# A change to a kernel

A Trainium2 kernel in raw Bass. Each change is traced through the code before it is run; then its result is given, and at the end why.

## The inputs

The reference program's inputs, by name, type and shape:

~~~text
L0_attn_src: float32 [4, 1024, 128]
L0_attn_ln1_g: float32 [128]
L0_attn_ln1_b: float32 [128]
L0_attn_ln2_g: float32 [128]
L0_attn_ln2_b: float32 [128]
L0_attn_W1: float32 [128, 512]
L0_attn_b1: float32 [512]
L0_attn_W2: float32 [512, 128]
L0_attn_b2: float32 [128]
L0_ffn_gate_w: float32 [8, 128]
L0_ffn_w1: float32 [8, 512, 128]
L0_ffn_b1: float32 [8, 512]
L0_ffn_w2: float32 [8, 128, 512]
L0_ffn_b2: float32 [8, 128]
L0_ffn_sw1: float32 [512, 128]
L0_ffn_sb1: float32 [512]
L0_ffn_sw2: float32 [128, 512]
L0_ffn_sb2: float32 [128]
L0_c: float32 [4, 128]
L0_wmod: float32 [128, 768]
~~~

## The kernel

This version passes the check below. Parts that the changes do not touch are left out, as marked.

~~~python
from contextlib import ExitStack
import concourse.bass as bass
from concourse import mybir
F32 = mybir.dt.float32
F16 = mybir.dt.float16
U8 = mybir.dt.uint8
BF16 = mybir.dt.bfloat16
I32 = mybir.dt.int32
ALU = mybir.AluOpType
ACT = mybir.ActivationFunctionType
AX = mybir.AxisListType
P = 128
D = 128
F = 512
B = 4
S = 1024
NT = 32
NU = 8
# ... lines 19 to 25 stand in the diff
NTL = 2 * NT * P // TOKS + 7
SHARED = NX - 1
# ... lines 28 to 42 left out
def steps(at, period=8, count=NU, late=None, later=0):
    out = {}
    for u in range(count):
# ... lines 46 to 52 stand in the diff
FF_1, FF_1B = steps(17, late="ff_1"), steps(19, late="ff_1b")
FF_R, FF_RB = steps(18, late="ff_r"), steps(20, late="ff_rb")
FF_2 = steps(21, late="ff_2")
LN3_A, LN3_N, LN3_B = steps(23, late="ln3_a"), steps(25, late="ln3_n"), steps(26, late="ln3_b")
LN4_A, LN4_N, LN4_B = steps(27, late="ln4_a"), steps(29, late="ln4_n"), steps(30, late="ln4_b")
PAYLOAD, H2_T = steps(32, late="payload"), steps(34, late="h2_T")
GATE, ROUTE_A, ROUTE_X = steps(35, late="gate"), steps(36, late="route_a"), steps(37, late="route_x")
# ... lines 60 to 68 left out
def adaln_block_kernel(nc, src, c_t, wmod, ln1_g, ln1_b, ln2_g, ln2_b, aw1, ab1, aw2, ab2,
                       gate_t, w1_t, b1_t, w2_t, b2_r, out):
    ctx = ExitStack()
    with ctx:
        def sb(name, shape, dt=F32, stack=ctx):
            return stack.enter_context(nc.sbuf_tensor(name, shape, dt))
        def sem(name):
            return ctx.enter_context(nc.semaphore(name))
        V, A, T, G, Y = nc.vector, nc.scalar, nc.tensor, nc.gpsimd, nc.sync
        X = sb("X", [P, NT, D])
        H = sb("H", [P, NT, D])
        MOD = sb("MOD", [P, B, 7, D])
        SA, CA1, GA, SB, CB1, GB, BA = range(7)
        rows = sb("rows", [P, 4, D])
# ... lines 83 to 95 left out
        ones2 = sb("ones2", [P, P], F16)
        nidx = sb("nidx", [2, 1])
# ... lines 98 to 110 stand in the diff
        mhalf = sb("mhalf", [P, 4])
        nmean = sb("nmean", [P, NSC, 4])
        PAY = sb("PAY", [P, 2, 4, 2, ROW], I32)
        RT = sb("RT", [P, 2, 4, 5, 8])
# ... lines 115 to 123 left out
        codes = sb("codes", [P, 8])
        eoff = sb("eoff", [P, 8])
        lower = sb("lower", [P, P], BF16)
        onesb = sb("onesb", [P, P], BF16)
        xh = sb("xh", [P, F], F16)
# ... lines 129 to 132 left out
        ps = [ctx.enter_context(nc.psum_tensor(f"ps{i}", [P, 512], F32)) for i in range(8)]
        SM, ST, VO = ps[0:2], ps[2:4], ps[4]
# ... lines 135 to 141 left out
        wm = sb("wm", [P, 768], F32, misc0)
        b2row = sb("b2row", [2, NX + 1, D], F32, misc0)
# ... lines 144 to 162 stand in the diff
        i32f = sb("i32f", [P, 16])
        nti = sb("nti", [P, 8])
        tri = sb("tri", [1, 8, 8])
# ... lines 166 to 183 left out
        g32 = sb("g32", [P, NG, 4 * TOKS])
        gh = sb("gh", [P, NG, 4 * TOKS], F16)
# ... lines 186 to 199 stand in the diff
        d_xt = [sem(f"d_xt{i}") for i in range(NR)]
        d_xm = [sem(f"d_xm{i}") for i in range(NM)]
        d_y = [sem(f"d_y{i}") for i in range(NY)]
# ... lines 203 to 218 stand in the diff
        v_scaled = [sem(f"v_scaled{i}") for i in range(4)]
        v_shifted = [sem(f"v_shifted{i}") for i in range(4)]
        s_pool = sem("s_pool")
        p_split, p_xb, p_att, p_rest, p_tok = (
            sem(f"p_{n}") for n in "split xb att rest tok".split())
        p_rstd = [sem(f"p_rstd{i}") for i in range(4)]
        p_shifted = [sem(f"p_shifted{i}") for i in range(4)]
# ... lines 226 to 230 left out
        def unit(t, u):
            return t[:, 4 * u:4 * u + 4, :]
# ... lines 233 to 241 left out
        def bank(*use):
            return MISC[bank_of[use][0]]
        def full(*use):
            i, before = bank_of[use]
            return m_full[i], before + 1
        def freed(*use):
            i, before = bank_of[use]
# ... lines 249 to 256 stand in the diff
        w2f = w2c[:].rearrange("p e j h d -> p (e j h d)").bitcast(U8)
        b2f = b2s[:].rearrange("p e d -> p (e d)").bitcast(U8)
        b1f = b1c[:].rearrange("p e j -> p (e j)")
        def turned(u):
            return unit(H, u).rearrange("p t d -> p (t d)").bitcast(F16).rearrange("p (h n) -> p h n", h=2)
# ... lines 262 to 265 left out
        def tensor_program():
# ... lines 267 to 274 left out
            def take(*use):
                ring.append(ring.pop(0))
# ... lines 277 to 355 stand in the diff
                    t = T.transpose(bk[:, 128 * j:128 * j + 128], view[:, j, :], ident[:])
                fill(t, name, u)
            def layer1(name, u, j, w1, xhi, xlo):
                bk = take(name, u, j)
                cs = slice(128 * j, 128 * j + 128)
# ... lines 361 to 363 left out
            def layer2(name, u, rh, rl, w2, brow):
                bk = take(name, u)
# ... lines 366 to 375 left out
            def modulate(b):
                for hlf in range(2):
                    bk = take("mod", b, hlf)
# ... lines 379 to 385 left out
            def first_layer(q, xhi, xlo, weights):
                for half in range(2):
                    bk = hold(4 + 2 * (q % 2) + half, ("first", q, half))
# ... lines 389 to 395 left out
            def second_layer(q, weights, bias):
                bk = take("second", q)
# ... lines 398 to 427 left out
            def expert_second(q):
                e = T.snap(columns.pop(q - NSH) * 2)
                second_layer(q, lambda j: [w2f[:, 4 * D * j + 2 * D * hl:][:, bass.ds(e, 2 * D)].bitcast(F16)
                                           for hl in range(2)], b2f[:, bass.ds(e >> 3, 2 * D)].bitcast(F16))
            for k in range(FIRST, LAST + 1):
                if k == ALIAS:
                    ring.insert(0, 3)
                if 0 <= k < 64:
# ... lines 436 to 444 stand in the diff
                        T.wait_ge(c_made, MADE["gt"])
                    T.wait_ge(*freed("h2T", u))
                    for t in range(4):
                        o = bk[:, 8 * t:8 * t + 8]
# ... lines 449 to 452 left out
                    fill(t, "gate", u)
                if k == -20:
# ... lines 455 to 468 stand in the diff
                    T.wait_ge(p_shifted[0], u + 1)
                    transposed("hT", u, unit(H, u))
                for u in X1_T.get(k, ()):
                    if norm_on_scalar(u):
                        T.wait_ge(p_shifted[1], u + 1)
                    else:
                        T.wait_ge(v_shifted[1], u - NU + 3)
# ... lines 476 to 495 left out
                for u in H2_T.get(k, ()):
                    bk = take("h2T", u).bitcast(F16)
# ... lines 498 to 502 left out
                for u in ROUTE_P.get(k, ()):
                    s = u % 2
                    bk = take("rank", u)
# ... lines 506 to 517 left out
                if k == COUNTS:
                    bk = take("counts")
                    T.wait_ge(v_car, NU + 1)
                    fill(T.matmul(bk[:, 0:8], onesb[:], CARB[:], start=True, stop=True), "counts")
                for t in ATT_A.get(k, ()):
                    bk = take("att", t)
# ... lines 524 to 534 left out
        def scalar_program():
# ... lines 536 to 580 left out
            for k in range(FIRST, LAST + 1):
                if k == ALIAS:
                    A.wait_ge(p_att, NT)
                if 0 <= k < 64:
                    for hf in range(2):
                        A.wait_ge(s_st, 2 * k + hf + 1)
                        A.activation(PT[:, k % 2, hf, :], ST[hf][:], ACT.Exp).then_inc(a_exp, 1)
                if 1 <= k <= 64:
# ... lines 589 to 596 stand in the diff
                    A.activation(pieces[n][1], staged(n), ACT.Copy).then_inc(a_split, 1)
                if k == -21:
# ... lines 599 to 628 stand in the diff
                    for j in range(2):
# ... lines 630 to 633 left out
                for u in H2_T.get(k, ()):
                    A.wait_ge(*full("h2T", u))
# ... lines 636 to 657 left out
                for u in ROUTE_X.get(k, ()):
                    ex = RT[:, u % 2, :, 0, :]
# ... lines 660 to 668 left out
        def vector_program():
            count = 0
            def did(ins):
                nonlocal count
                count += 1
                ins.then_inc(s_dve, 1)
                return count
# ... lines 676 to 698 left out
            def rest(u, j):
# ... lines 700 to 710 left out
            def tile_send(q):
# ... lines 712 to 723 left out
                else:
# ... lines 725 to 727 left out
                    V.tensor_tensor(ysb[:, i % NY], y, XM[:, i, :, 0:1].bitcast(F32).broadcast_to([P, 2, D]),
                                    ALU.mult).then_inc(frees("second", q), 1)
            normed = {}
            wide = [P, 4, 8]
# ... lines 732 to 747 stand in the diff
                        V.wait_ge(d_max, 16 * n)
                    V.tensor_copy(nmT[:], bank("nm", n)[0:32, 0:64].bitcast(F16)).then_inc(frees("nm", n), 1)
                for u in LN1_D.get(k, ()):
                    low("hT", u, hTh[:, u % 2, :], hTl[:, u % 2, :])
# ... lines 752 to 768 left out
                for u in ROUTE_A.get(k, ()):
                    s = u % 2
                    ex, lg = RT[:, s, :, 0, :], RT[:, s, :, 4, :]
                    V.wait_ge(*full("gate", u))
                    V.tensor_copy(lg, bank("gate", u)[:, 0:32].rearrange("p (t e) -> p t e", e=8)).then_inc(
                        frees("gate", u), 1)
# ... lines 775 to 777 left out
                for u in ROUTE_C.get(k, ()):
# ... lines 779 to 786 left out
                    V.wait_ge(s_dve, did(V.tensor_reduce(SLF[:, s], OO[:, s], AX.X, ALU.add)))
# ... lines 788 to 790 left out
                    V.wait_ge(s_dve, did(V.tensor_reduce(gs8[:, s], MB[:, s].rearrange("p t e -> p e t"), AX.X, ALU.add)))
# ... lines 792 to 804 stand in the diff
                    V.wait_ge(c_made, MADE["iota"])
                    V.wait_ge(c_made, MADE["tri"])
                    V.tensor_copy(cnt[:], bank("counts")[:, 0:8]).then_inc(frees("counts"), 1)
                    V.wait_ge(*freed("counts"))
                    V.wait_ge(s_dve, did(V.tensor_tensor(padf[:], cnt[0:1], base[0:1], ALU.add)))
# ... lines 810 to 824 left out
                    V.wait_ge(s_dve, did(V.tensor_tensor(eidf[:], eidf[:], oct8[:].unsqueeze(1).broadcast_to([1, NW, 8]),
                                                         ALU.mult)))
                    V.wait_ge(s_dve, did(V.tensor_reduce(word[:], eidf[:], AX.X, ALU.add)))
                    V.tensor_copy(EID[:], word[:]).then_inc(v_eid, 1)
                    V.wait_ge(s_dve, did(V.tensor_tensor(gj[:], ge[:], jump[:].unsqueeze(1).broadcast_to(tw), ALU.mult)))
                    V.wait_ge(s_dve, did(V.tensor_reduce(sums[:, 1], gj[:], AX.X, ALU.add)))
# ... lines 831 to 841 stand in the diff
                for u in LN1_B.get(k, ()):
                    b = u // 2
                    V.wait_ge(s_dve, mod_done[b])
                    scaled(0, u, unit(H, u), bc(MOD[:, b, CA1, :])).then_inc(v_scaled[0], 1)
# ... lines 846 to 869 left out
                for u in ROUTE_B.get(k, ()):
                    s = u % 2
                    ex, eq, p2 = (RT[:, s, :, n, :] for n in range(3))
# ... lines 873 to 905 left out
                for b in GATES.get(k, ()):
# ... lines 907 to 914 left out
                    V.tensor_tensor(MOD[:, b, GA, :], MOD[:, b, GA, :], rows[:, 2, :], ALU.mult).then_inc(v_gate, 1)
                    V.wait_ge(v_gate, b + 1)
                if k == -21:
                    V.wait_ge(a_sig, 1)
                    V.wait_ge(s_dve, did(V.tensor_scalar(sE[:], sE[:], 1.0, None, ALU.add)))
                    V.wait_ge(s_dve, did(V.reciprocal(sE[:], sE[:])))
# ... lines 921 to 935 stand in the diff
                for u in LN2_N.get(k, ()):
                    if not norm_on_scalar(u):
                        normalise(1, 8 + u, u, unit(H, u), unit(H, u))
                for u in LN3_N.get(k, ()):
                    if not norm_on_scalar(u):
                        normalise(2, u, u, unit(H, u), unit(H, u))
# ... lines 942 to 955 stand in the diff
                q = tile_of(k, "send")
                if q is not None:
                    tile_send(q)
            for u in range(NU):
# ... lines 960 to 964 left out
        def gpsimd_program():
            count = 0
            def did(ins):
                nonlocal count
                count += 1
                ins.then_inc(s_pool, 1)
                return count
            def select(tile, cond, fill, base_, pattern, cm):
                return G.affine_select(out=tile, in_=tile, compare_op=cond, fill=fill, base=base_, pattern=pattern,
                                       channel_multiplier=cm)
            def zeros_then(t, value=0.0):
                G.wait_ge(s_pool, did(G.memset(t, value)))
            def diag(t, base_=0):
                return select(t, ALU.not_equal, 1.0, base_, [[-1, t.shape[-1]]], 1)
# ... lines 979 to 986 left out
            def rest(u, j):
# ... lines 988 to 994 left out
            for k in range(FIRST, LAST + 1):
                if k == ALIAS:
                    G.wait_ge(p_att, NT)
                for u in FF_R.get(k, ()):
                    if u < 6:
                        rest(u, 1)
                for u in FF_RB.get(k, ()):
                    if u < 6:
                        rest(u, 3)
# ... lines 1004 to 1009 stand in the diff
                    rstd(0, u, u)
                for u in LN1_B.get(k, ()):
                    G.wait_ge(v_scaled[0], u + 1)
                    G.tensor_tensor(unit(H, u), unit(H, u), bc(MOD[:, u // 2, SA, :]), ALU.add).then_inc(p_shifted[0], 1)
                for u in RESIDUAL.get(k, ()):
                    G.wait_ge(v_gate, u // 2 + 1)
# ... lines 1016 to 1028 left out
                for t in range(4):
                    for u in DISPATCH[t].get(k, ()):
                        if t == 0:
                            G.wait_ge(v_slots, u + 1)
                            G.wait_ge(a_pay, u + 1)
# ... lines 1034 to 1036 left out
                                rows_d, bass.IndirectOffsetOnAxis(ap=SL[:, u % 2, c, t:t + 1], axis=0),
                                PAY[:, u % 2, t, c, :], None).then_inc(d_sent[u % 2], 16)
# ... lines 1039 to 1084 stand in the diff
                           channel_multiplier=4).then_inc(c_made, 1)
                    for e in range(8):
                        G.memset(codes[:, e:e + 1], float(8 - e))
                        z = G.memset(eoff[:, e:e + 1], float(e * CAP))
                    z.then_inc(c_made, 1)
                    G.wait_ge(d_small, 112)
# ... lines 1091 to 1103 left out
                for u in PAYLOAD.get(k, ()):
# ... lines 1105 to 1110 left out
                    half = PAY[:, u % 2].bitcast(F16)
# ... lines 1112 to 1119 left out
        def sync_program():
# ... lines 1121 to 1137 left out
            Y.dma_start(ab1c[:], ab1).then_inc(d_small, 16)
            Y.dma_start(b1c[:], b1_t.rearrange("p (e j) -> p e j", j=4)).then_inc(d_small, 16)
            for i, v in enumerate((ln1_g, ln1_b)):
                Y.dma_start(rows[:, i, :], v.rearrange("(a n) -> a n", a=1).broadcast_to([P, D])).then_inc(d_small, 16)
            for k in range(FIRST, LAST + 1):
                if k == ALIAS:
# ... lines 1144 to 1168 stand in the diff
                    Y.dma_start(staged(n), pieces[n][0]).then_inc(d_stg[n % NSTG], 16)
                if k == 69:
                    Y.wait_ge(c_made, MADE["padr"])
# ... lines 1172 to 1201 left out
def kernel(**inputs):
# ... lines 1203 to 1209 left out
    b2 = np.concatenate([i["L0_ffn_b2"], i["L0_ffn_sb2"][None]])
# ... lines 1211 to 1231 left out
~~~

## The check

Each version is built for the chip and then run in the instruction-level simulator with its race detector on. The run must end, and the outputs must be finite and agree with the reference within bounds. A version can fail by a data race, a semaphore race, a deadlock, NaN or inf, wrong values, a read of memory that it has not written, or a refusal by the build. The simulator fills memory that was never written with NaN and refuses most reads of bytes that still belong to an earlier tile.

## Change 1, to the kernel above

~~~diff
--- before.py
+++ after.py
@@ -19,7 +19,6 @@
 NX = 9
 EPS = 1e-5
 BIG = -1e9
-KB = S + 64
 TOKS = 256
 CAP = NT * P + TOKS
 ROW = D + 2
@@ -46,7 +45,10 @@
         k = LATE[u][late] + later if late in LATE.get(u, ()) else at + period * u
         out.setdefault(k, []).append(u)
     return out
-QUERIES, MAX_A, MAX_B, MAX_C = (steps(k, 4, 16) for k in (-11, -5, -4, -3))
+KEYS, VALUES, MAX_A, MAX_B, MAX_C = (steps(k, 4, 16) for k in (-8, -5, -2, -2, -1))
+PAIRS = steps(-1, 2, NT)
+AHEAD = 6
+STATIC = {-20: 0, -15: 1, -11: 2}
 LN1_A, LN1_N, LN1_B, LN1_C, LN1_D, RESIDUAL = (steps(k) for k in (-22, -19, -18, -16, -15, 9))
 LN2_A, LN2_N, LN2_B = steps(12, late="ln2_a"), steps(13, late="ln2_n"), steps(14, late="ln2_b")
 X1_T, X1_LO = steps(15, late="x1_T"), steps(16, late="x1_lo")
@@ -98,13 +100,9 @@
         stg = sb("stg", [P, NSTG, F])
         ident = sb("ident", [P, P])
         id16 = sb("id16", [P, P], F16)
-        idb = sb("idb", [P, P], BF16)
-        i2 = sb("i2", [64, 32], F16)
-        qm3 = sb("qm3", [96, 3, 4])
-        qmask = sb("qmask", [96, 4])
-        d32 = sb("d32", [32, 4, 32], BF16)
-        smm = sb("smm", [32, 3, 96], BF16)
-        stm = sb("stm", [P, 3, F], BF16)
+        own = sb("own", [64, 64], F16)
+        far = sb("far", [64, P], F16)
+        edge = sb("edge", [P, 2, P], BF16)
         st6 = sb("st6", [P, NSC, 4, 6])
         mv = sb("mv", [P, NSC, 4, 2])
         vn = sb("vn", [P, NSC, 4, 2])
@@ -144,19 +142,19 @@
         b2hi = sb("b2hi", [2, NX + 1, D], F16, misc0)
         misc0.close()
         att = ExitStack()
-        QB = sb("QB", [P, 4, 4, 8, 128], F16, att)
-        KS = sb("KS", [P, 4, 2, KB], F16, att)
-        QS = sb("QS", [96, 4, F], F16, att)
         PT = sb("PT", [P, 2, 2, F], F32, att)
-        VP = sb("VP", [P, 2, 16, 32], F32, att)
         OS = sb("OS", [P, 2, 2, 2, 64], F32, att)
+        atile = sb("atile", [P, 2, D], F32, att)
+        mx = sb("mx", [P, 2, 4, 8], F32, att)
+        nm = sb("nm", [P, 8, 4], F16, att)
+        nmT = sb("nmT", [32, 128], F16, att)
+        rden = sb("rden", [P, 2, 8, 2], F32, att)
+        VW = sb("VW", [P, 2, 2, 2, D], F32, att)
+        VP = sb("VP", [P, 2, 2, 8, 48], F32, att)
         hTh = sb("hTh", [P, 2, F], F16, att)
         hTl = sb("hTl", [P, 2, F], F16, att)
-        mx = sb("mx", [P, 2, 8, 4], F32, att)
-        nm = sb("nm", [P, 4, 8], F16, att)
-        nmT = sb("nmT", [32, 128], F16, att)
-        rden = sb("rden", [P, 2, 16], F32, att)
-        atile = sb("atile", [P, 2, D], F32, att)
+        QB = sb("QB", [P, 3, 8, 4, 2, 64], F16, att)
+        KS = sb("KS", [P, 3, 2, 8, 256], F16, att)
         att.close()
         cnt = sb("cnt", [P, 8])
         t32 = sb("t32", [P, 8, 16])
@@ -186,14 +184,18 @@
         gl = sb("gl", [P, NG, 4 * TOKS], F16)
         ysb = sb("ysb", [P, NY, 2, D])
         YB = sb("YB", [P, NT, D])
-        scr = nc.dram_tensor("scr_heads", (NU, 2, P, F), F16, kind="Internal").ap()
+        keys_d = nc.dram_tensor("scr_keys", (3, 8, 2, 8, B * S), F16, kind="Internal").ap()
+        queries_d = nc.dram_tensor("scr_queries", (16, 3, 8, 2, 8, 256), F16, kind="Internal").ap()
+        values_d = nc.dram_tensor("scr_values", (B * S, D), F32, kind="Internal").ap()
         rows_d = nc.dram_tensor("scr_rows", (8 * CAP + TOKS, ROW), I32, kind="Internal").ap()
         back_d = nc.dram_tensor("scr_back", (2 * NT * P, D), F32, kind="Internal").ap()
         d_x = [sem(f"d_x{u}") for u in range(NU)]
-        d_ct, d_wm, d_rows, d_small, d_one = sem("d_ct"), sem("d_wm"), sem("d_rows"), sem("d_small"), sem("d_one")
+        d_ct, d_wm, d_rows, d_small = sem("d_ct"), sem("d_wm"), sem("d_rows"), sem("d_small")
         d_stg = [sem(f"d_stg{i}") for i in range(NSTG)]
         d_hT = sem("d_hT")
-        d_heads = sem("d_heads")
+        d_kept = sem("d_kept")
+        d_keys = [sem(f"d_keys{i}") for i in range(3)]
+        d_values = [sem(f"d_values{i}") for i in range(2)]
         d_max = sem("d_max")
         d_sent = [sem(f"d_sent{i}") for i in range(2)]
         d_pads, d_out = sem("d_pads"), sem("d_out")
@@ -203,16 +205,16 @@
         d_back = [sem(f"d_back{u}") for u in range(NU)]
         c_made = sem("c_made")
         MADE = {name: n + 1 for n, name in enumerate(
-            "half id nidx qm d32 smm vp one id16 idb i2 stm ones onesb lower tok codes gt iota tri padr".split())}
+            "half id nidx own far onesb edge vp id16 ones lower tok codes gt iota tri padr".split())}
         m_full = [sem(f"m_full{i}") for i in range(8)]
         m_free = [sem(f"m_free{i}") for i in range(8)]
         s_sm, s_st, s_vo = sem("s_sm"), sem("s_st"), sem("s_vo")
-        a_sig, a_b2, a_hi, a_split, a_exp, a_vp, a_os, a_pay, a_ex = (
-            sem(f"a_{n}") for n in "sig b2 hi split exp vp os pay ex".split())
+        a_sig, a_b2, a_hi, a_split, a_exp, a_vp, a_os, a_pay, a_ex, a_far = (
+            sem(f"a_{n}") for n in "sig b2 hi split exp vp os pay ex far".split())
         a_norm = [sem(f"a_norm{i}") for i in range(4)]
         s_dve = sem("s_dve")
-        v_sig, v_silu, v_b2, v_halo, v_mod, v_gate, v_qb, v_max, v_nm, v_rest, v_res = (
-            sem(f"v_{n}") for n in "sig silu b2 halo mod gate qb max nm rest res".split())
+        v_sig, v_silu, v_b2, v_own, v_mod, v_gate, v_max, v_nm, v_rest, v_res = (
+            sem(f"v_{n}") for n in "sig silu b2 own mod gate max nm rest res".split())
         v_lm, v_mb, v_slots, v_car, v_pad, v_eid, v_rwi, v_xT, v_g, v_y, v_out, v_x2 = (
             sem(f"v_{n}") for n in "lm mb slots car pad eid rwi xT g y out x2".split())
         v_seed = [sem(f"v_seed{i}") for i in range(4)]
@@ -249,8 +251,14 @@
             return m_free[i], before + 1
         def frees(*use):
             return m_free[bank_of[use][0]]
-        def vo_use(what, k):
-            return (1 if k == 0 else 2 * k) if what == "values" else min(2 * k + 3, 128)
+        def first_half(n):
+            return n % 4 == 0
+        def last_half(n):
+            return n % 4 == 3
+        def stored(n):
+            return n // 2 + (2 if n % 2 and not last_half(n) else 1)
+        def values_landed(n):
+            return 16 * sum(3 if first_half(i) or last_half(i) else 2 for i in range(n % 2, n + 1, 2))
         def norm_on_scalar(u):
             return u < NU - 2
         wflat1 = [w[:].rearrange("p e f -> p (e f)").bitcast(U8) for w in (w1h, w1l)]
@@ -277,79 +285,65 @@
                 return hold(ring[-1], use)
             def fill(ins, *use):
                 ins.then_inc(m_full[bank_of[use][0]], 1)
+            def window(k):
+                n, c = k // 4, k % 4
+                return lambda rows, g: KS[0:rows, n % 3, c % 2, g, P * (c // 2):P * (c // 2) + P]
+            def queries(k):
+                n, c = k // 4, k % 4
+                return lambda rows, g: QB[0:rows, n % 3, g, c].rearrange("p h q -> p (h q)")
+            def beyond(k):
+                return {0: 0, 15: 1}.get(k % 16)
             def scores(k):
-                n, j = k // 4, k % 4
-                b, jb = k // 16, k % 16
-                v = 1 if jb == 0 else 2 if jb == 15 else 0
-                if k == 0:
-                    T.wait_ge(c_made, MADE["stm"])
-                    T.wait_ge(c_made, MADE["idb"])
-                    T.wait_ge(d_one, 16)
-                if j == 0:
+                n, c = k // 4, k % 4
+                keys, query, v = window(k), queries(k), beyond(k)
+                if c == 0:
                     T.wait_ge(d_max, 16 * (n + 1))
                 for hf in range(2):
                     if k:
                         T.wait_ge(a_exp, 2 * (k - 1) + hf + 1)
-                    T.matmul(ST[hf][:], idb[:], stm[:, v, :], start=True, stop=False, skip_group_check=True)
-                    for gg in range(2):
-                        g = 2 * hf + gg
-                        t = T.matmul(ST[hf][:, 256 * gg:256 * gg + 256], KS[0:97, g, b % 2, 64 * jb:64 * jb + 128],
-                                     QB[0:97, n % 4, g, 2 * j:2 * j + 2, :].rearrange("p c x -> p (c x)"),
-                                     start=False, stop=(gg == 1), skip_group_check=True)
+                    if v is not None:
+                        T.matmul(ST[hf][:].rearrange("p (g x) -> p g x", x=P), edge[:, v],
+                                 onesb[:].unsqueeze(1).broadcast_to([P, 4, P]), start=True, stop=False,
+                                 skip_group_check=True)
+                    for gg in range(4):
+                        t = T.matmul(ST[hf][:, P * gg:P * gg + P], keys(121, 4 * hf + gg), query(121, 4 * hf + gg),
+                                     start=v is None, stop=True, skip_group_check=True)
                     t.then_inc(s_st, 1)
             def weigh(k):
                 T.wait_ge(a_exp, 2 * k + 2)
-                if k < 63:
-                    T.wait_ge(a_vp, k + 2)
-                else:
-                    T.wait_ge(a_os, k)
+                T.wait_ge(a_vp, k // 2 + 1)
+                if k >= 2:
+                    T.wait_ge(a_os, k - 1)
+                o = VO[:, P * (k % 2):P * (k % 2) + P]
                 for r in range(2):
                     for hh in range(2):
                         for j in range(4):
-                            h = 8 * r + 2 * j + hh
-                            g, hi = h // 4, h % 4
-                            p = PT[:, k % 2, g // 2, 256 * (g % 2):256 * (g % 2) + 256].rearrange(
-                                "p (c h q) -> p c h q", c=2, h=4)[:, :, hi, :]
-                            t = T.matmul(VO[32 * j:32 * j + 32, 64 * r:64 * r + 64].rearrange("p (c q) -> p c q", c=2),
-                                         VP[:, k % 2, h, :], p, start=(hh == 0), stop=(hh == 1),
-                                         tile_position=(0, 32 * j), skip_group_check=True)
+                            t = T.matmul(o[32 * j:32 * j + 32, 64 * r:64 * r + 64],
+                                         VP[:, (k // 2) % 2, k % 2, 4 * r + j, 16 * hh:16 * hh + 32],
+                                         PT[:, k % 2, r, P * j + 64 * hh:P * j + 64 * hh + 64],
+                                         start=(hh == 0), stop=(hh == 1), tile_position=(0, 32 * j), skip_group_check=True)
                 t.then_inc(s_vo, 1)
-            def smax(n, c):
-                i = c % 2
-                u = n // 2
-                cb = 8 * (n % 4) + c
-                v = 1 if cb == 0 else 2 if cb == 31 else 0
-                if n == 0 and c == 0:
-                    T.wait_ge(c_made, MADE["smm"])
-                    T.wait_ge(c_made, MADE["d32"])
-                    T.wait_ge(v_halo, 1)
+            def smax(k):
+                n, c = k // 4, k % 4
+                keys, query, v = window(k), queries(k), beyond(k)
+                if k == 0:
+                    T.wait_ge(c_made, MADE["edge"])
                 if c == 0:
-                    T.wait_ge(v_qb, n + 1)
-                if cb == 15:
-                    T.wait_ge(d_heads, 96 * (u + 2))
-                if 8 * n + c >= 2:
-                    T.wait_ge(v_max, 8 * n + c - 1)
-                T.matmul(SM[i][:, 0:384].rearrange("p (g k) -> p g k", g=4), d32[:].rearrange("p h q -> p (h q)"),
-                         smm[:, v].unsqueeze(1).broadcast_to([32, 4, 96]), start=True, stop=False, skip_group_check=True)
-                for g in range(4):
-                    t = T.matmul(SM[i][:, 96 * g:96 * g + 96], QB[0:96, n % 4, g, c, :],
-                                 KS[0:96, g, (u // 2) % 2, 32 * cb:32 * cb + 96], start=False, stop=(g == 3),
+                    if n < 3:
+                        T.wait_ge(v_own, n + 1)
+                        T.wait_ge(a_far, n + 1)
+                    T.wait_ge(d_keys[n % 3], 96 * (n // 3 + 1))
+                for hf in range(2):
+                    if k:
+                        T.wait_ge(v_max, 2 * (k - 1) + hf + 1)
+                    if v is not None:
+                        T.matmul(SM[hf][:].rearrange("p (g x) -> p g x", x=P), onesb[:],
+                                 edge[:, v].unsqueeze(1).broadcast_to([P, 4, P]), start=True, stop=False,
                                  skip_group_check=True)
-                t.then_inc(s_sm, 1)
-            def values(k):
-                b, jb = k // 16, k % 16
-                if k == 0:
-                    T.wait_ge(c_made, MADE["i2"])
-                elif k == 1:
-                    T.wait_ge(a_vp, 1)
-                else:
-                    T.wait_ge(a_os, k - 1)
-                if jb in (0, 6):
-                    T.wait_ge(d_heads, 96 * (2 * b + (jb == 6) + 1))
-                for g in range(4):
-                    t = T.matmul(VO[:, 32 * g:32 * g + 32], KS[0:64, g, b % 2, 64 * jb:64 * jb + 128], i2[:],
-                                 start=True, stop=True)
-                t.then_inc(s_vo, 1)
+                    for gg in range(4):
+                        t = T.matmul(SM[hf][:, P * gg:P * gg + P], query(120, 4 * hf + gg), keys(120, 4 * hf + gg),
+                                     start=v is None, stop=True, skip_group_check=True)
+                    t.then_inc(s_sm, 1)
             def transposed(name, u, view):
                 bk = take(name, u)
                 for j in range(4):
@@ -436,9 +430,14 @@
                     scores(k)
                 if 1 <= k <= 64:
                     weigh(k - 1)
-                if 0 <= k + 9 < 64:
-                    for c in range(2):
-                        smax((k + 9) // 4, 2 * ((k + 9) % 4) + c)
+                for n in MAX_B.get(k, ()):
+                    bk = take("nm", n)
+                    if n == 0:
+                        T.wait_ge(c_made, MADE["id16"])
+                    T.wait_ge(v_nm, n + 1)
+                    fill(T.transpose(bk[0:32, 0:64].bitcast(F16), nm[:].rearrange("p g c -> p (g c)"), id16[:]), "nm", n)
+                if 0 <= k + AHEAD < 64:
+                    smax(k + AHEAD)
                 for u in GATE.get(k, ()):
                     bk = take("gate", u)
                     if u == 0:
@@ -455,14 +454,6 @@
                     modulate(0)
                 for n in MODULATE.get(k, ()):
                     modulate(n + 1)
-                if 0 <= k + 1 < 64:
-                    values(k + 1)
-                for n in MAX_B.get(k, ()):
-                    bk = take("nm", n)
-                    if n == 0:
-                        T.wait_ge(c_made, MADE["id16"])
-                    T.wait_ge(v_nm, n + 1)
-                    fill(T.transpose(bk[0:32, 0:64].bitcast(F16), nm[:].rearrange("p g c -> p (g c)"), id16[:]), "nm", n)
                 for u in LN1_C.get(k, ()):
                     if u == 0:
                         T.wait_ge(c_made, MADE["id"])
@@ -589,8 +580,9 @@
                     n = k - 1
                     if n % 2 == 0 and n >= 4:
                         A.wait_ge(*full("att", n // 2 - 2))
-                    A.wait_ge(s_vo, vo_use("weigh", n))
-                    A.activation(OS[:, (n // 2) % 2, :, n % 2, :], VO[:, 0:128].rearrange("p (r q) -> p r q", r=2),
+                    A.wait_ge(s_vo, n + 1)
+                    A.activation(OS[:, (n // 2) % 2, :, n % 2, :],
+                                 VO[:, P * (n % 2):P * (n % 2) + P].rearrange("p (r q) -> p r q", r=2),
                                  ACT.Copy).then_inc(a_os, 1)
                 for n in SPLIT.get(k, ()):
                     A.wait_ge(d_stg[n % NSTG], 16 * (n // NSTG + 1))
@@ -599,30 +591,31 @@
                     A.wait_ge(d_ct, 16)
                     A.activation(sE[:], ct[:], ACT.Exp, scale=-1.0).then_inc(a_sig, 1)
                 if k == -14:
-                    A.wait_ge(c_made, MADE["one"])
-                    A.dma_start(KS[96:97].rearrange("p a b (c d) -> p (a b c) d", d=KB // 8),
-                                xh[0:64, 0:KB // 8]).then_inc(d_one, 16)
                     A.wait_ge(d_small, 112)
                     A.activation(b2hi[:], b2row[:], ACT.Copy).then_inc(a_b2, 1)
-                if 0 <= k + 1 < 64:
-                    n = k + 1
-                    if n == 0:
+                for m in PAIRS.get(k, ()):
+                    n = m // 2
+                    if m == 0:
                         A.wait_ge(c_made, MADE["vp"])
-                    A.wait_ge(s_vo, vo_use("values", n))
-                    vo = VP[:, n % 2].rearrange("p (i hh) c -> p i hh c", hh=2)
-                    for hh in range(2):
-                        z = A.activation(
-                            vo[:, :, hh, 16 * hh:16 * hh + 8],
-                            VO[:, 0:128].rearrange("p (i hh d) -> p i hh d", hh=2, d=8)[:, :, hh, :], ACT.Copy)
+                    A.wait_ge(d_values[n % 2], values_landed(n))
+                    if m >= 2:
+                        A.wait_ge(s_vo, 2 * m - 2)
+                    for w in range(2):
+                        z = A.activation(VP[:, m % 2, w].rearrange("p i (a x) -> p i a x", a=3)[:, :, 0:3:2, 0:8],
+                                         VW[:, n % 2, w, m % 2].rearrange("p (a i x) -> p i a x", a=2, x=8), ACT.Copy)
                     z.then_inc(a_vp, 1)
+                if k in STATIC:
+                    i = STATIC[k]
+                    if i == 0:
+                        A.wait_ge(c_made, MADE["far"])
+                    A.activation(KS[0:64, i].rearrange("p a g (w x) -> p (a g w) x", x=P),
+                                 far[:].unsqueeze(1).broadcast_to([64, 32, P]), ACT.Copy).then_inc(a_far, 1)
                 for u in LN1_C.get(k, ()):
                     if u >= 2:
-                        A.wait_ge(d_hT, 32 * (u - 1))
+                        A.wait_ge(d_hT, 144 * (u - 1))
                     high("hT", u, hTh[:, u % 2, :])
                 for u in X1_T.get(k, ()):
-                    if u == 0:
-                        A.wait_ge(d_one, 16)
-                    else:
+                    if u:
                         A.wait_ge(*full("ff1", u - 1, 3))
                     high("x1T", u, xh[:])
                 for u in FF_1.get(k, ()):
@@ -732,16 +725,11 @@
             for k in range(FIRST, LAST + 1):
                 if k == ALIAS:
                     V.wait_ge(p_att, NT)
-                for n in QUERIES.get(k, ()):
-                    V.wait_ge(d_heads, 96 * (n // 2 + 1))
-                    if n == 0:
-                        V.wait_ge(s_dve, masks_done)
-                    if n >= 4:
-                        V.wait_ge(s_st, 8 * (n - 3))
-                    q = QS[:, :, 256 * (n % 2):256 * (n % 2) + 256].rearrange("p g (c q) -> p g c q", q=32)
-                    for h in range(4):
-                        z = V.tensor_scalar(QB[0:96, n % 4, :, :, 32 * h:32 * h + 32], q, qmask[:, h:h + 1], None, ALU.mult)
-                    z.then_inc(v_qb, 1)
+                for n in MAX_A.get(k, ()):
+                    V.wait_ge(v_max, 8 * n + 8)
+                    if n:
+                        V.wait_ge(*full("nm", n - 1))
+                    V.tensor_scalar(nm[:], mx[:, n % 2].rearrange("p c g -> p g c"), -1.0, None, ALU.mult).then_inc(v_nm, 1)
                 for n in MAX_C.get(k, ()):
                     V.wait_ge(*full("nm", n))
                     if n:
@@ -792,13 +780,13 @@
                     V.wait_ge(s_dve, did(V.tensor_tensor(CAR[:], CAR[:], gs8[:, s], ALU.add)))
                     V.tensor_copy(CARB[:], CAR[:]).then_inc(v_car, 1)
                 for t in ATT_B.get(k, ()):
-                    o = bank("att", t)[:, 0:256].rearrange("p (h c) -> p h c", c=16)
+                    o = bank("att", t)[:, 0:256].rearrange("p (g h c) -> p g h c", h=2, c=16)
                     V.wait_ge(*full("att", t))
-                    V.wait_ge(s_dve, did(V.reciprocal(rden[:, t % 2, :], o[:, :, 8])))
+                    V.wait_ge(s_dve, did(V.reciprocal(rden[:, t % 2], o[:, :, :, 8])))
                     if t >= 2:
                         V.wait_ge(p_att, t - 1)
-                    V.tensor_tensor(atile[:, t % 2, :].rearrange("p (h d) -> p h d", d=8), o[:, :, 0:8],
-                                    rden[:, t % 2, :].unsqueeze(2).broadcast_to([P, 16, 8]), ALU.mult).then_inc(
+                    V.tensor_tensor(atile[:, t % 2, :].rearrange("p (h g d) -> p g h d", h=2, d=8), o[:, :, :, 0:8],
+                                    rden[:, t % 2].unsqueeze(3).broadcast_to([P, 8, 2, 8]), ALU.mult).then_inc(
                         frees("att", t), 1)
                 if k == COUNTS:
                     V.wait_ge(*full("counts"))
@@ -831,11 +819,6 @@
                     V.wait_ge(s_dve, did(V.scalar_tensor_tensor(sums[:, 1], til[:], float(TOKS), sums[:, 1], ALU.mult,
                                                                 ALU.add)))
                     V.tensor_scalar(RWI[:], sums[:, 1], float(8 * CAP), None, ALU.min).then_inc(v_rwi, 1)
-                for n in MAX_A.get(k, ()):
-                    V.wait_ge(v_max, 8 * n + 8)
-                    if n:
-                        V.wait_ge(*full("nm", n - 1))
-                    V.tensor_scalar(nm[:], mx[:, n % 2].rearrange("p c g -> p g c"), -1.0, None, ALU.mult).then_inc(v_nm, 1)
                 for u in LN1_A.get(k, ()):
                     V.wait_ge(d_x[u], 16)
                     stats(0, u, unit(X, u))
@@ -921,15 +904,18 @@
                     V.wait_ge(s_dve, did(V.tensor_tensor(sT[:], ct[:], sE[:], ALU.mult)))
                     V.tensor_copy(sBc[:], sT[:].unsqueeze(2).broadcast_to([P, 4, P])).then_inc(v_silu, 1)
                 if k == -14:
-                    for s in (0, KB - 32):
-                        z = V.memset(KS[0:96, :, :, s:s + 32], 0.0)
-                    z.then_inc(v_halo, 1)
-                    V.wait_ge(c_made, MADE["qm"])
-                    masks_done = did(V.tensor_reduce(qmask[:], qm3[:].rearrange("p s h -> p h s"), AX.X, ALU.add))
                     V.wait_ge(a_b2, 1)
                     V.wait_ge(c_made, MADE["nidx"])
                     V.wait_ge(s_dve, did(V.memset(b2s[:], 0.0)))
                     V.scalar_tensor_tensor(b2s[0:2], b2hi[:], nidx[:], b2row[:], ALU.mult, ALU.add).then_inc(v_b2, 1)
+                if k in STATIC:
+                    i = STATIC[k]
+                    V.memset(KS[64:P, i], 1.0)
+                    V.memset(QB[64:P, i], 0.0)
+                    if i == 0:
+                        V.wait_ge(c_made, MADE["own"])
+                    V.tensor_copy(QB[0:64, i].rearrange("p g c h q -> p (g c h) q"),
+                                  own[:].unsqueeze(1).broadcast_to([64, 64, 64])).then_inc(v_own, 1)
                 if k == 4:
                     V.memset(CAR[:], 0.0)
                     V.memset(CARB[:], 0.0).then_inc(v_car, 1)
@@ -942,14 +928,15 @@
                 for u in LN4_N.get(k, ()):
                     if not norm_on_scalar(u):
                         normalise(3, 8 + u, u, unit(H, u), unit(X, u))
-                if 0 <= k + 9 < 64:
-                    n = (k + 9) // 4
-                    for c in range(2 * ((k + 9) % 4), 2 * ((k + 9) % 4) + 2):
-                        V.wait_ge(s_sm, 8 * n + c + 1)
-                        if c == 0 and n >= 2:
+                if 0 <= k + AHEAD < 64:
+                    i = k + AHEAD
+                    n, c = i // 4, i % 4
+                    for hf in range(2):
+                        V.wait_ge(s_sm, 2 * i + hf + 1)
+                        if c == 0 and hf == 0 and n >= 2:
                             V.wait_ge(v_nm, n - 1)
-                        V.tensor_reduce(mx[:, n % 2, c, :], SM[c % 2][:, 0:384].rearrange("p (g k) -> p g k", g=4), AX.X,
-                                        ALU.max).then_inc(v_max, 1)
+                        V.tensor_reduce(mx[:, n % 2, c, 4 * hf:4 * hf + 4], SM[hf][:].rearrange("p (g k) -> p g k", g=4),
+                                        AX.X, ALU.max).then_inc(v_max, 1)
                 q = tile_of(k, "rest")
                 if q is not None:
                     tile_rest(q)
@@ -1004,6 +991,8 @@
                 for u in LN3_A.get(k, ()):
                     rstd(2, u, u)
                 for t in ATT_B.get(k, ()):
+                    if t % 4 == 0:
+                        G.wait_ge(d_kept, 16 * (t // 4 + 1))
                     G.wait_ge(*freed("att", t))
                     G.tensor_tensor(H[:, t, :], H[:, t, :], atile[:, t % 2, :], ALU.add).then_inc(p_att, 1)
                 for u in LN1_A.get(k, ()):
@@ -1039,46 +1028,29 @@
                 for n in SPLIT.get(k, ()):
                     G.wait_ge(a_split, n + 1)
                     G.tensor_tensor(pieces[n][2], staged(n), pieces[n][1], ALU.subtract).then_inc(p_split, 1)
+                if k == -22:
+                    zeros_then(own[:])
+                    select(own[:], ALU.not_equal, 32768.0, 0, [[-1, 64]], 1).then_inc(c_made, 1)
+                    zeros_then(far[:])
+                    G.wait_ge(s_pool, did(select(far[:], ALU.is_ge, -32768.0, 0, [[1, P]], -1)))
+                    select(far[:], ALU.is_ge, -32768.0, 64, [[-1, P]], 1).then_inc(c_made, 1)
                 if k == -19:
-                    zeros_then(qm3[:], 1.0)
-                    G.wait_ge(s_pool, did(select(qm3[:], ALU.is_ge, 0.0, 0, [[-32, 3], [-8, 4]], 1)))
-                    select(qm3[:], ALU.is_ge, 0.0, 7, [[32, 3], [8, 4]], -1).then_inc(c_made, 1)
-                    zeros_then(d32[:])
-                    select(d32[:], ALU.not_equal, 1.0, 0, [[0, 4], [-1, 32]], 1).then_inc(c_made, 1)
-                    zeros_then(smm[:])
-                    G.wait_ge(s_pool, did(select(smm[:], ALU.is_ge, BIG, 0, [[0, 3], [1, 96]], -1)))
-                    G.wait_ge(s_pool, did(select(smm[:], ALU.is_ge, BIG, 64, [[0, 3], [-1, 96]], 1)))
-                    G.wait_ge(s_pool, did(select(smm[:, 1], ALU.is_ge, BIG, -32, [[1, 96]], 0)))
-                    select(smm[:, 2], ALU.is_ge, BIG, 63, [[-1, 96]], 0).then_inc(c_made, 1)
+                    G.memset(onesb[:], 1.0).then_inc(c_made, 1)
+                    zeros_then(edge[:])
+                    G.memset(edge[0:1, 0, 0:32], BIG)
+                    G.memset(edge[0:1, 1, 96:P], BIG).then_inc(c_made, 1)
                 if k == -14:
                     zeros_then(VP[:])
-                    for r in range(2):
-                        vv = VP[:, r].rearrange("p (i hh) c -> p i hh c", hh=2)
-                        for hh in range(2):
-                            z = G.memset(vv[:, :, hh, 16 * hh + 8:16 * hh + 9], 1.0)
-                    z.then_inc(c_made, 1)
-                    G.memset(xh[0:64, 0:KB // 8], 1.0).then_inc(c_made, 1)
+                    G.memset(VP[:].rearrange("p s w i (a x) -> p (s w i) a x", a=3)[:, :, 0:3:2, 8:9], 1.0)
                 if k == -11:
+                    G.wait_ge(v_b2, 1)
+                    G.memset(VW[0:32, 0, 0, 0], 0.0)
+                    G.memset(VW[96:P, 1, 1, 1], 0.0).then_inc(c_made, 1)
                     zeros_then(id16[:])
                     diag(id16[:]).then_inc(c_made, 1)
-                    zeros_then(idb[:])
-                    diag(idb[:]).then_inc(c_made, 1)
-                    zeros_then(i2[:])
-                    G.wait_ge(s_pool, did(diag(i2[:])))
-                    diag(i2[:], -32).then_inc(c_made, 1)
-                    zeros_then(stm[:])
-                    for v in range(3):
-                        m = stm[:, v, :].rearrange("p (gc h q) -> p gc h q", gc=4, h=4)
-                        for gg in range(2):
-                            mm = m[:, 2 * gg:2 * gg + 2]
-                            G.wait_ge(s_pool, did(select(mm, ALU.is_ge, BIG, 0, [[-32, 2], [0, 4], [-1, 32]], 1)))
-                            G.wait_ge(s_pool, did(select(mm, ALU.is_ge, BIG, 64, [[32, 2], [0, 4], [1, 32]], -1)))
-                    G.wait_ge(s_pool, did(select(stm[:, 1], ALU.is_ge, BIG, -32, [[0, F]], 1)))
-                    select(stm[:, 2], ALU.is_ge, BIG, 95, [[0, F]], -1).then_inc(c_made, 1)
                 if k == 4:
                     zeros_then(ones2[:])
                     G.memset(ones2[0:2], 1.0).then_inc(c_made, 1)
-                    G.memset(onesb[:], 1.0).then_inc(c_made, 1)
                     zeros_then(lower[:], 1.0)
                     select(lower[:], ALU.is_gt, 0.0, 0, [[1, P]], -1).then_inc(c_made, 1)
                     G.iota(TOK[:].rearrange("p (u t) c -> p u t c", t=4), pattern=[[F, NU], [1, 4], [NT * P, 2]], base=0,
@@ -1144,25 +1116,56 @@
                     Y.wait_ge(p_att, NT)
                 for n in MAX_C.get(k, ()):
                     Y.wait_ge(*freed("nm", n))
-                    if n >= 4:
-                        Y.wait_ge(s_st, 8 * (n - 3))
-                    Y.dma_start(QB[96:97, n % 4].rearrange("p g c x -> p (g c) x"), nmT[:]).then_inc(d_max, 16)
+                    Y.dma_start(QB[120:121, n % 3].rearrange("p g c h q -> p (g c) (h q)"), nmT[:]).then_inc(d_max, 16)
                 for u in LN1_D.get(k, ()):
-                    b, i = u // 2, u % 2
+                    if u:
+                        Y.wait_ge(d_kept, 16 * u)
+                        Y.wait_ge(d_hT, 144 * u)
+                    Y.wait_ge(p_shifted[0], u + 1)
+                    Y.dma_start(values_d[F * u:F * u + F, :].rearrange("(t p) d -> p t d", p=P), unit(H, u)).then_inc(d_kept, 16)
                     Y.wait_ge(*freed("hT", u))
-                    Y.dma_start(scr[u, 0], hTh[:, i, :]).then_inc(d_hT, 16)
-                    Y.dma_start(scr[u, 1], hTl[:, i, :]).then_inc(d_hT, 16)
-                    Y.wait_ge(d_hT, 32 * (u + 1))
-                    if u:
-                        Y.wait_ge(v_qb, 2 * u)
-                    if u % 2 == 0 and b >= 2:
-                        Y.wait_ge(s_st, 32 * (b - 1))
-                    off = 32 + F * (u % 2)
-                    part = [scr[u, hl].rearrange("(g r) n -> r g n", r=32) for hl in range(2)]
-                    for s, hl in enumerate((0, 1, 0)):
-                        Y.dma_start(KS[32 * s:32 * s + 32, :, b % 2, off:off + F], part[hl]).then_inc(d_heads, 16)
-                    for s, hl in enumerate((0, 0, 1)):
-                        Y.dma_start(QS[32 * s:32 * s + 32, :, :], part[hl]).then_inc(d_heads, 16)
+                    for i, part in enumerate((hTl, hTh, hTh)):
+                        Y.dma_start(keys_d[i, :, :, :, F * u:F * u + F].rearrange("d h g x -> (h g) d x"),
+                                    part[:, u % 2, :]).then_inc(d_hT, 16)
+                    for n in (2 * u, 2 * u + 1):
+                        for i, part in enumerate((hTh, hTh, hTl)):
+                            Y.dma_start(queries_d[n, i].rearrange("d h g x -> (h g) d x"),
+                                        part[:, u % 2, 256 * (n % 2):256 * (n % 2) + 256]).then_inc(d_hT, 16)
+                for n in KEYS.get(k, ()):
+                    if n < 3:
+                        Y.wait_ge(v_own, n + 1)
+                    else:
+                        Y.wait_ge(s_st, 8 * (n - 2))
+                    Y.wait_ge(d_hT, 144 * stored(n))
+                    for h in range(2):
+                        rows_ = slice(64 + 32 * h, 88 + 32 * h)
+                        Y.dma_start(QB[rows_, n % 3, :, :, h].rearrange("p g c q -> p (g c) q"),
+                                    queries_d[n, :, :, h].rearrange("s d g (c q) -> (s d) (g c) q", q=64)
+                                    ).then_inc(d_keys[n % 3], 16)
+                        keys = keys_d[:, :, h].rearrange("s d g x -> (s d) g x")
+                        for par in range(2):
+                            x = 256 * n - 32 + 64 * par
+                            lo = 32 if first_half(n) and par == 0 else 0
+                            hi = 224 if last_half(n) and par == 1 else 256
+                            Y.dma_start(KS[rows_, n % 3, par, :, lo:hi], keys[:, :, x + lo:x + hi]).then_inc(d_keys[n % 3], 16)
+                for n in VALUES.get(k, ()):
+                    if n < 2:
+                        Y.wait_ge(c_made, MADE["vp"])
+                    else:
+                        Y.wait_ge(a_vp, 2 * n - 2)
+                    Y.wait_ge(d_kept, 16 * stored(n))
+                    for par in range(2):
+                        x = 256 * n - 32 + 64 * par
+                        o = VW[:, n % 2, par]
+                        if par == 0 and first_half(n):
+                            Y.dma_start(o[32:P, 0], values_d[x + 32:x + P, :]).then_inc(d_values[n % 2], 16)
+                            Y.dma_start(o[:, 1], values_d[x + P:x + 2 * P, :]).then_inc(d_values[n % 2], 16)
+                        elif par == 1 and last_half(n):
+                            Y.dma_start(o[:, 0], values_d[x:x + P, :]).then_inc(d_values[n % 2], 16)
+                            Y.dma_start(o[0:96, 1], values_d[x + P:x + P + 96, :]).then_inc(d_values[n % 2], 16)
+                        else:
+                            Y.dma_start(o, values_d[x:x + 2 * P, :].rearrange("(w p) d -> p w d", p=P)).then_inc(
+                                d_values[n % 2], 16)
                 for n in LOAD.get(k, ()):
                     if n >= NSTG:
                         Y.wait_ge(p_split, n - NSTG + 1)
~~~

### Trace

1. The hunks, in order.
- Constants: `KB` goes; `KEYS`, `VALUES`, `PAIRS`, `AHEAD = 6`, `STATIC` arrive; `MAX_A/B/C` move to -2, -2, -1.
- SBUF: mask tiles replaced by `own`, `far`, `edge`.
- `att` stack: reordered; `VW` new; `VP`, `QB`, `KS`, `nm`, `mx`, `rden` reshaped.
- DRAM `keys_d`, `queries_d`, `values_d`; semaphores `d_kept`, `d_keys[3]`, `d_values[2]`; `d_one`, `d_heads` go.
- `MADE` list reordered; `a_far`, `v_own` added.
- Helpers `stored`, `values_landed`.
- TensorE: `scores`, `weigh`, `smax` rewritten on `ST`, `VO`, `SM`; `values` removed; `MAX_B` moved.
- ScalarE: `OS` copy from halves of `VO`; `PAIRS` copy `VW` to `VP`; `KS[0:64]` fill; `d_hT` threshold 144; `d_one` wait removed.
- VectorE: `QUERIES` removed; `MAX_A` moved; `ATT_B` layout; `STATIC` fill of `KS[64:P]`, `QB`; reduce into `mx`.
- GpSimd: `d_kept` wait; new constants; memsets on `VP`, `VW`.
- Sync: stores to DRAM, `KEYS` and `VALUES` loads, `nmT` into `QB[120:121]`.

2. `c_made` count. New names before "ones": half, id, nidx, own, far, onesb, edge, vp, id16. The printed increments are `own` and `far` at k=-22, `onesb` and `edge` at k=-19, the `VW[96:P, 1, 1, 1]` memset and `id16` at k=-11, `ones2` at k=4: six names between nidx and ones, six increments. The lines for half, id, nidx are left out. `MADE["vp"]` = 8 is produced by `G.memset(VW[96:P, 1, 1, 1], 0.0).then_inc(c_made, 1)`.

3. Does `MADE["vp"]` cover the ones column of `VP`? At k=-14, `G.memset(VP[:]...[:, :, 0:3:2, 8:9], 1.0)` now carries no increment; the old form ended in `z.then_inc(c_made, 1)`. The next GpSimd lines are `G.wait_ge(v_b2, 1)`, a wait on VectorE, and the two `VW` memsets. `weigh` reads `VP[..., 16*hh:16*hh+32]`, columns 0-31 and 16-47, which hold columns 8 and 40, on all 128 partitions. Its chain is `a_vp`, from ScalarE, which waited `c_made >= 8`. That increment sits on a memset of partitions 96-127. The Trainium skill, GPSIMD Engine Reference, calls completion the condition that reads and writes are done on all eight cores, idle ones included, and warns that consecutive Pool instructions are no barrier between cores. Each core handles its share in queue order, so core k reports on the later memset only after its share of the earlier one. The warning concerns a Pool read of another core's partitions, and no Pool instruction reads here. The order is carried by the later completion, not by a semaphore on the write itself. Same pattern: `VW[0:32, 0, 0, 0]` and `edge[0:1, 0, 0:32]`. It is the weakest closure so far.

4. `STATIC` on VectorE. `V.memset(KS[64:P, i], 1.0)` and `V.memset(QB[64:P, i], 0.0)` precede the copy that increments `v_own`; the three writes are disjoint in partitions or tensors, and the VectorE queue is strict FIFO. `KEYS` n<3 waits `v_own >= n+1` before DMAs into rows 64:88 and 96:120. The DMA into `QB[120:121, n % 3]` waits `freed("nm", n)`, behind `v_nm`, `v_max >= 8n+8`, `smax`, which waited `v_own`. ScalarE writes `KS[0:64, i]`, disjoint partitions; `smax` waits `a_far`. Every byte of `KS[0:121]` has a writer, including columns 0:32 and 224:256 that the edge DMAs skip.

5. Aliasing with `misc0`. `misc0.close()` precedes `att`, so `att` reuses the bytes of `wm` (3072), `b2row` (5120), `b2hi` (2560) and any tiles in lines left out. New offsets per partition: `PT` 0-8192, `OS` -10240, `atile` -11264, `mx` -11520, `nm` -11584, `nmT` -11840, `rden` -11968, `VW` -16064, `VP` -22208, `hTh` -24256, `hTl` -26304, then `QB` and `KS` of 24576 each. If `wm` starts the stack, the three end at 10752, under `PT`, `OS`, `atile`. The new `G.wait_ge(v_b2, 1)` guards `VW`. `VP`, cleared at k=-14 with no wait, and `QB`, `KS`, filled from k=-20, lie above 16064. `wm` is read by `modulate` on the TensorE queue; the `MODULATE` schedule and lines 135-141 are left out, so no overlap follows from the printed lines. `att` totals 75456 bytes against about 83 KiB before; space shrinks.

6. `d_hT`: 3 + 6 DMAs per u = 144. `stored`: n=0→1, 1→2, 2→2, 3→2, 5→4, 15→8. Window n=1 spans tokens 224-543, crossing into u=1, so 2 is right. Sync waits `d_hT >= 144u` and `d_kept >= 16u` before issuing round u, so each threshold is a complete round. Schedule: u stores at k=-15+8u; `KEYS` n at -8+4n. n=1 at k=-4 needs u=1 (k=-7); n=5 at k=12 needs u=3 (k=9); n=13 at k=44 needs u=7 (k=41). No wait precedes its own producer. `high("hT", u)` waits `144*(u-1)`, the round that read slot u%2.

7. `d_keys`: 2×(1+2) = 6 DMAs = 96. Slot reuse waits `s_st >= 8(n-2)`, the last scores of block n-3; n=3 at k=4 needs scores 0-3. `smax(12)` runs at k=6, after it. The next increments on `d_keys[n%3]` follow scores of block n, which follow the TensorE wait. `d_max`: the `nmT` copy n waits `16n`, and DMA n+1 is behind `smax(4n+7)` at k=4n+1, after `scores(4n)` waited. Closed.

8. `d_values`: n=0 issues 3 DMAs (48), n=1 2 (32), n=2 2 (80), n=3 3 (80), as `values_landed` gives. Reload of slot n%2 waits `a_vp >= 2n-2`, pair m=2n-3, its last reader. `PAIRS` m waits `s_vo >= 2m-2`, the last weigh on `VP` slot m%2; weigh(2m-3) is issued at k=2m-2 and needs `a_exp` from k=2m-3, which ScalarE issued before `PAIRS` m at k=2m-1. No cycle. n=3, par=1 leaves `VW[96:P, 1, 1, 1]` with n=1's finite values; n=4 leaves `VW[0:32, 0, 0, 0]` with n=2's. `edge` gives those keys -1e9, so weight 0.

9. `VO` bank. Are `weigh(k)` and the copy of `VO` half k-1 concurrent in bank `ps[4]`? `weigh(k)` waits only `a_os >= k-1`, the copy n=k-2. The copy n=k-1 reads the other 128 columns of the same bank, all quadrants, after `s_vo >= k`. `weigh(k)` also waits `a_exp >= 2k+2`, the exps of step k; on ScalarE the copy n=k-1 is issued at step k after those exps. So TensorE may start `weigh(k)` once the second exp completes, exactly when ScalarE starts the copy of n=k-1. `a_vp >= k//2+1`: pair m is issued at step 2m-1, before copy n=2m-1 (step 2m), so it does not cover k=2m or k=2m+1. Does `scores(k+1)`, ahead of `weigh(k)` on TensorE, close it? It waits `a_exp >= 2k+2` and `d_max`; neither follows the copy. `MAX_B` and `smax` at step k wait on VectorE only. The old code closed this: `weigh` waited `a_vp >= k+2` behind `values`, and `a_os >= k` at k=63. For k=1: `weigh(1)` writes `VO[:, 128:256]` with no `a_os` wait while ScalarE reads `VO[:, 0:128]`. The Trainium skill, PSUM — Partial Sum Buffer, states that two engines on one bank and quadrant collide even on disjoint columns. Nothing printed orders the pair at `weigh(1)`.

10. Remaining places. `MAX_A` n at k=4n-2 needs `v_max >= 8n+8`, from the reduce of i=4n+3 at k=4n-3: met. `H` overwrite waits `d_kept`. The head order (g h) of `VP` matches `atile`'s "(h g d)". Each `start=True` score matmul is a single-matmul group; after `edge`, the bits are set and the adds are right. Operand partitions start at 0, 64 or 96. The `d_one` wait left with its `xh` DMA.

11. Weighing. The unordered TensorE write and ScalarE read in bank `ps[4]` (step 9) arises at `weigh(1)` and ranks first; it is a bank conflict rather than a byte overlap, so a detector that compares bytes alone would let it through. The unsignalled `VP` memset (step 3) is a weaker candidate of the same class. The forecast is a data race.

Verdict before the run: it fails with a data race (chance of passing: 35 in 100).

### Result

The version failed with a data race.

~~~text
RaceCondition: Serialization hazard (Pool instruction with Q7 core 6 writing SBUF partitions 96-111 then Pool instruction with Q7 core 0 writing SBUF partitions 96-111): the earlier instruction is Pool instruction #27 and engine Pool is only synchronized with Pool instructions through #26 when the current instruction issues; two Q7 cores both reading, or both writing, the same 16 SBUF partitions at the same time can corrupt data and hang the Pool engine (seen on trn2 hardware). Make the Pool engine wait for the earlier instruction's completion before it issues the current one.
Earlier instruction:
I-12944 :  PL Memset wait:S[s_pool]>=10 out=[dt.float32@VP_set+8:[[1536, 128], [48, 32], [32, 2]]] mode=Const constant=1065353216 
Current instruction:
I-12947 :  PL Memset out=[dt.float32@VW_set+99200:[[1024, 32], [1, 128]]] mode=Const constant=0  update:S[c_made]++1
~~~

## Trying a fix

The message pairs Pool #27, the ones memset of `VP` at k=-14, with the memset of `VW[96:P, 1, 1, 1]` at k=-11. Cores are counted from the operand's start partition: core 6 serves partitions 96-111 of the first, core 0 those of the second. `VP`'s memset lost its signal, so Pool is synchronized only through #26; `v_b2` says nothing of it. The new `VW` line sets this off. The same slip follows: `zeros_then(id16[:])` puts core 6 on partitions 96-111 with no wait on the `VW` memset. This repair supplies Pool waits on both completions; `s_pool` and the existing `c_made` increment give them without touching more bytes. Separately, step 9's bank conflict is real: `weigh` needs `a_os >= k`.

~~~diff
--- before.py
+++ after.py
@@ -313,6 +313,6 @@
                 T.wait_ge(a_exp, 2 * k + 2)
                 T.wait_ge(a_vp, k // 2 + 1)
-                if k >= 2:
-                    T.wait_ge(a_os, k - 1)
+                if k:
+                    T.wait_ge(a_os, k)
                 o = VO[:, P * (k % 2):P * (k % 2) + P]
                 for r in range(2):
@@ -1042,9 +1042,10 @@
                 if k == -14:
                     zeros_then(VP[:])
-                    G.memset(VP[:].rearrange("p s w i (a x) -> p (s w i) a x", a=3)[:, :, 0:3:2, 8:9], 1.0)
+                    zeros_then(VP[:].rearrange("p s w i (a x) -> p (s w i) a x", a=3)[:, :, 0:3:2, 8:9], 1.0)
                 if k == -11:
                     G.wait_ge(v_b2, 1)
                     G.memset(VW[0:32, 0, 0, 0], 0.0)
                     G.memset(VW[96:P, 1, 1, 1], 0.0).then_inc(c_made, 1)
+                    G.wait_ge(c_made, MADE["vp"])
                     zeros_then(id16[:])
                     diag(id16[:]).then_inc(c_made, 1)
~~~

Both core shifts around `VW[96:P, 1, 1, 1]` now have a completed instruction before them, and the `did` counter keeps later `s_pool` thresholds right. `MADE["vp"]` is 8, the count this memset supplies. The wait on `a_os >= k` needs the copy that ScalarE issues at step k, while `weigh(k)` comes at step k+1, so no cycle appears. Left-out lines and the aliased `att` bytes could still hide a second fault, but a pass is more likely. Chance of passing: 72 in 100.

The patched version passed the check.

The run confirms that the patched lines pass; the patched version was not run on a chip. The two Pool waits cure the fault. The `id16` wait and `a_os >= k` were not tested alone; the latter gives up the overlap of `weigh` with the `OS` copy. "`VP`'s memset lost its signal, so Pool is synchronized only through #26" is wrong: the missing thing was a Pool wait, which a signal on `c_made` would not have supplied.

## Why change 1 failed

Q7 cores are counted from the start partition of the operand, so an operand that starts at 96 gives its partitions to other cores than an operand that starts at 0. Two cores that both write, or both read, the same 16 partitions need a completion wait between the instructions, even where the tensors differ. That rule comes from the message; the Trainium skill, GPSIMD Engine Reference, agrees that consecutive Pool instructions are no barrier. The message reports corruption and hangs seen on trn2, so a chip is at risk too.

Before the change, the printed GpSimd lines had no `VW[96:P]` memset behind the ones memset of `VP`, so its missing Pool wait did not matter there.

The trace in hindsight. The outcome was reached by another cause. Step 9 decided the forecast: `weigh(k)` against the `OS` copy in `ps[4]`. The run stopped at the Pool hazard, and no run tested that conflict alone. The patched version closes it with `a_os >= k`, so whether the check would have reported it is not shown.

Step 3 named both racing memsets and the missing increment, then closed wrongly. "Each core handles its share in queue order" does not order two different cores on one partition range. "The order is carried by the later completion" addressed readers of `VP`, not the two writes. Step 11 ranked this second; it came first.

Step 5 rested on left-out lines and a guessed position of `wm`. Its "about 83 KiB before; space shrinks" is false: the `att` tiles before the change total 74432 bytes, so the new 75456 is 1024 bytes more.

Two smaller statements are also inexact, without effect on the outcome. Step 9 has `MAX_B` and `smax` wait "on VectorE only", but `smax` also waits on `a_far` and `d_keys`. Step 10's list of start partitions omits 32, where `weigh` writes for `j` = 1.

To carry over. When a change adds a GpSimd compute instruction, such as the memset of `VW[96:P]`, count the cores from the start partition of its operand and compare them with those of the GpSimd instructions before and after it. Where two different cores both write, or both read, the same 16 partitions, GpSimd must wait for the earlier instruction's completion before it issues the later one, even when the tensors differ; so must a read of what another core wrote. Where the same core serves those partitions in both, this hazard does not arise.
